# A change to a kernel

A Trainium2 kernel in raw Bass. Each change is traced through the code before it is run; then its result is given, and at the end why.

## The inputs

From the reference program:

~~~python
kernel_name = 'mk_conv_seq_d2_conv_nchw512_r2_a267be'
~~~

The reference program's inputs, by name, type and shape:

~~~text
x: float32 [8, 256, 32, 32]
L0_conv_gamma: float32 [256]
L0_conv_beta: float32 [256]
L0_conv_w_qkv: float32 [768, 256]
L0_conv_b_qkv: float32 [768]
L0_conv_w_proj: float32 [256, 256]
L0_conv_b_proj: float32 [256]
L1_conv_gn_w: float32 [256]
L1_conv_gn_b: float32 [256]
L1_conv_qkv_w: float32 [768, 256]
L1_conv_proj_w: float32 [256, 256]
L1_conv_proj_b: float32 [256]
~~~

## The kernel

This version passes the check below. Parts that the changes do not touch are left out, as marked.

~~~python
from contextlib import ExitStack
import numpy as np
import concourse.bass as bass
from concourse import mybir
F32 = mybir.dt.float32
F32R = mybir.dt.float32r
ALU = mybir.AluOpType
ACT = mybir.ActivationFunctionType
AX = mybir.AxisListType
LAYERS, B, C, S = 2, 8, 256, 1024
HEADS, GROUPS = 8, 32
EPS = 1e-5
HD = C // HEADS
SCALE = float(HD) ** -0.5
P = 128
CT = C // P
HG = HEADS // CT
NT = S // P
HALF = 512
NH = S // HALF
BLOCKS = LAYERS * B
SLOTS = BLOCKS * CT
UNITS = NH * NT * HG
KROWS = 3 * HD
MROW = KROWS
POOLED = 7
ADDS = POOLED - 1
POOLED_LAST = 4
QUARTERS = 2 * NH
STAGE_DMAS = 2 * 3
MAX_BANKS = 3
MAX_GROUP = HG * NH
LEAD = 4
AHEAD = NT * HG + LEAD
LATER = 1
PV_AT = 3
DENSE_AT = 1
SUMS_AT = 10
ROW_AT = 7
DIVIDE_AT = (1, 2, 2, 3)
BREAK_AT = 36
STATS_AT = (23, 26, 28, 33)
GN_AT = 51
NORMALISE_AT = (13, 17, 25, 29)
LOOP_FROM, LOOP_SLOTS = 1, 4
LOOPS = (SLOTS - 4) // LOOP_SLOTS
class Slot:
    def __init__(self, n, j, phase):
        self.n, self.j = n, j
        self.g = phase % 2
        self.qk = phase % 2
        self.v = (phase // 2) % 2
        self.phase = phase
def plain(n):
    return Slot(n, n // 2, n % 4)
def looped(i, k):
    return Slot(LOOP_SLOTS * i + LOOP_FROM + k, 2 * i + (LOOP_FROM + k) // 2, (LOOP_FROM + k) % 4)
def run_slots(eng, slot):
    slot(plain(0), first=True)
    with eng.Fori(0, LOOPS) as i:
        for k in range(LOOP_SLOTS):
            slot(looped(i, k))
    for n in range(LOOP_FROM + LOOPS * LOOP_SLOTS, SLOTS):
        slot(plain(n), has_next=n + 1 < SLOTS, has_second=n + 2 < SLOTS, has_third=n + 3 < SLOTS)
def max_unit_at(n, u):
    w = AHEAD + u
    return (n, w) if w < UNITS else (n + 1, w - UNITS)
def max_row_at(n, u):
    e = (AHEAD + u - ROW_AT) // MAX_GROUP
    return (n, e) if e < NT else (n + 1, e - NT)
def max_bank(u):
    if u < BREAK_AT:
        return u % MAX_BANKS
    return 1 if u == BREAK_AT else (u - 1) % MAX_BANKS
def attention_layers(nc, x, w_qkv, w_proj, pars, bias_v, bias_proj, ident_in, group_in, out):
    nc.disable_value_cache = True
    ctx = ExitStack()
    with ctx:
        def sb(name, shape, dt=F32):
            return ctx.enter_context(nc.sbuf_tensor(name, shape, dt))
        def bank(name):
            return ctx.enter_context(nc.psum_tensor(name, [P, HALF], F32))
        def sem(name):
            return ctx.enter_context(nc.semaphore(name))
        between = nc.dram_tensor("between", [B, CT, P, S], F32).ap()
# ... lines 86 to 90 left out
        ident = sb("ident", [P, P])
# ... lines 92 to 107 left out
        stage = {w: sb("stage_" + w, [P, S], F32R) for w in ("qh", "ql", "kh", "kl")}
        qs = [sb(f"qs{b}", [P, HG, S], F32R) for b in range(2)]
        ks = [sb(f"ks{b}", [P, HG, S], F32R) for b in range(2)]
        v = [sb(f"v{b}", [P, NT, C]) for b in range(2)]
        pt = [sb(f"pt{b}", [P, HG, HALF]) for b in range(4)]
        acc = [sb(f"acc{b}", [P, HG, HALF]) for b in range(NH)]
        raw_max = sb("raw_max", [P, 2, NT // NH, NH])
        neg_max = sb("neg_max", [P, 2, NT // NH])
        raw = sb("raw", [P, HALF])
        turned = sb("turned", [P, HALF])
        rden = sb("rden", [P, HALF // HD])
        att = sb("att", [P, CT, S])
        res = sb("res", [P, CT * NH, HALF])
# ... lines 121 to 124 left out
        ps_a = bank("ps_a")
# ... lines 126 to 130 left out
        stored = sem("stored")
        staged = [sem(f"staged_head{h}") for h in range(HG)]
# ... lines 133 to 143 left out
        qkl_done = sem("qkl_done")
# ... lines 145 to 147 left out
        proj_done = sem("proj_done")
        sm_ready = sem("sm_ready")
        max_done = sem("max_done")
        neg_done = sem("neg_done")
        mrow_ready = sem("mrow_ready")
        mrow_done = sem("mrow_done")
        st_ready = sem("st_ready")
        exp_done = sem("exp_done")
        pv_done = sem("pv_done")
# ... lines 157 to 164 left out
        def _(sp):
            def load_block(layer, src, image, parity):
                for ct in range(CT):
                    sp.dma_start(xn[parity][:, ct, :], src[image, ct]).then_inc(x_loaded, 16)
                sp.dma_start(par[:, parity, :], pars[layer]).then_inc(x_loaded, 16)
            def load_weights(layer):
                sp.dma_start(wq[:, :, :], w_qkv[layer]).then_inc(weights, 16)
                sp.dma_start(bv[:, :], bias_v[layer]).then_inc(weights, 16)
            def load_residual(layer, src, image):
                for ct in range(CT):
                    sp.dma_start(res[:, NH * ct:NH * ct + NH, :],
                                 src[image, ct].rearrange("p (h s) -> p h s", h=NH)).then_inc(res_loaded, 16)
                sp.dma_start(bp[:, :], bias_proj[layer]).then_inc(res_loaded, 16)
            def store_block(dst, j, image):
                for piece in range(CT * NH):
                    sp.wait_ge(proj_done, CT * NH * j + piece + 1)
                    h, ct = piece // CT, piece % CT
                    sp.dma_start(dst[image, ct][:, h * HALF:(h + 1) * HALF],
                                 res[:, NH * ct + h, :]).then_inc(stored, 16)
            def stage_slot(n, b):
                sp.wait_ge(qkl_done, 4 * n + 4)
                for h in range(HG):
                    for dst, parts in ((ks[b], ("kh", "kl", "kh")), (qs[b], ("qh", "qh", "ql"))):
                        for r, part in enumerate(parts):
                            sp.dma_start(dst[HD * r:HD * (r + 1), h, :].bitcast(F32),
                                         stage[part][HD * h:HD * (h + 1), :].bitcast(F32)).then_inc(staged[h], 16)
            load_block(0, x, 0, 0)
            sp.dma_start(group[:, :], group_in).then_inc(loaded, 16)
            sp.dma_start(ident[:, :], ident_in).then_inc(loaded, 16)
            load_weights(0)
            sp.wait_ge(x_loaded, 48)
            load_block(0, x, 1, 1)
            sp.dma_start(wp[:, :, :], w_proj[0]).then_inc(wproj_loaded, 16)
            stage_slot(0, 0)
            stage_slot(1, 1)
            def body(i, next_layer, done_layer):
                nsrc = x if next_layer == 0 else between
                dsrc, ddst = (x, between) if done_layer == 0 else (between, out)
                for k in range(LOOP_SLOTS):
                    s = looped(i, k)
                    if isinstance(i, int) and s.n == 2 * B - 2:
                        sp.wait_ge(qk_ready, 4 * 2 * B)
                        sp.wait_ge(v_done, 4 * B)
                        load_weights(1)
                        sp.wait_ge(weights, 64)
                    if s.g == 1:
                        sp.wait_ge(qkl_done, 4 * (2 * s.j + 2))
                        load_block(next_layer, nsrc, s.j + 2 - B * next_layer, s.v)
                    sp.wait_ge(st_ready, UNITS * s.n)
                    stage_slot(s.n + 1, 1 - s.qk)
                    if s.g == 1:
                        if not (isinstance(s.j, int) and s.j == 0):
                            sp.wait_ge(stored, 16 * CT * NH * s.j)
                        load_residual(done_layer, dsrc, s.j - B * done_layer)
                        continue
                    store_block(ddst, s.j - 1, s.j - 1 - B * done_layer)
                    if isinstance(i, int) and s.j == B:
                        sp.dma_start(wp[:, :, :], w_proj[1]).then_inc(wproj_loaded, 16)
                        sp.wait_ge(wproj_loaded, 32)
            turn = B // 2 - 1
            body(0, 0, 0)
# ... lines 226 to 228 left out
            with sp.Fori(turn + 1, LOOPS) as i:
                body(i, 1, 1)
            for n in range(LOOP_FROM + LOOPS * LOOP_SLOTS, SLOTS):
                s = plain(n)
                if n + 1 < SLOTS:
                    sp.wait_ge(st_ready, UNITS * n)
                    stage_slot(n + 1, 1 - s.qk)
                if s.g == 1:
                    sp.wait_ge(stored, 16 * CT * NH * s.j)
                    load_residual(1, between, s.j - B)
                else:
                    store_block(out, s.j - 1, s.j - 1 - B)
            store_block(out, BLOCKS - 1, B - 1)
            sp.wait_ge(stored, 16 * CT * NH * BLOCKS)
        @block.tensor
        def _(pe):
            def aux_free(mrows, sums, stats_done=None):
                if not (isinstance(mrows, int) and mrows == 0):
                    pe.wait_ge(mrow_done, mrows)
                if not (isinstance(sums, int) and sums == 0):
                    pe.wait_ge(norm_done, sums)
                if stats_done is not None:
                    pe.wait_ge(gm_done, stats_done)
            def scores_t(s, u):
                hf, t, h = u // (NT * HG), u // HG % NT, u % HG
                if not (isinstance(s.n, int) and UNITS * s.n + u < 2):
                    pe.wait_ge(exp_done, UNITS * s.n + u - 1)
                if t == 0:
                    pe.wait_ge(mrow_done, NT * s.n + HG * hf + h + 1)
                pe.matmul(ps_t[u % 2][:, :], ks[s.qk][0:KROWS + 1, h, t * P:(t + 1) * P],
                          qs[s.qk][0:KROWS + 1, h, hf * HALF:(hf + 1) * HALF],
                          start=True, stop=True).then_inc(st_ready, 1)
            def scores_for_max(slot_n, slot_qk, u):
                n, w = max_unit_at(slot_n, u)
                b = slot_qk if w >= AHEAD else 1 - slot_qk
                hf, h, t, kf = w // (NT * HG), w // MAX_GROUP % HG, w // NH % (NT // NH), w % NH
                if w % MAX_GROUP == 0 and hf == 0:
                    pe.wait_ge(staged[h], 16 * STAGE_DMAS * (n + 1))
                back = next(k for k in range(1, UNITS) if max_bank((u - k) % UNITS) == max_bank(u))
                if not isinstance(n, int) or UNITS * n + w >= back:
                    pe.wait_ge(max_done, UNITS * n + w - back + 1)
                c = hf * HALF + t * P
                pe.matmul(ps_m[max_bank(u)][:, :], qs[b][0:KROWS, h, c:c + P],
                          ks[b][0:KROWS, h, kf * HALF:(kf + 1) * HALF],
                          start=True, stop=True).then_inc(sm_ready, 1)
            def max_rows(n, e, sums, stats_done=None):
                pe.wait_ge(neg_done, NT * n + e + 1)
                aux_free(NT * n + e, sums, stats_done)
                for t in range(NT // NH):
                    mm = pe.matmul(ps_a[MROW:MROW + 1, t * P:(t + 1) * P], neg_max[:, e % 2, t:t + 1],
                                   ident[:, :], start=True, stop=True)
                mm.then_inc(mrow_ready, 1)
            def weighted_values(s, hf, t):
                half = NH * s.n + hf
                pe.wait_ge(exp_done, HG * (NT * half + t + 1))
                if t == 0:
                    if not (isinstance(half, int) and half == 0):
                        pe.wait_ge(raw_done, half)
                    if hf == 0:
                        pe.wait_ge(v_done, 4 * s.j + 4)
                for h in range(HG):
                    c = (s.g * HG + h) * HD
                    mm = pe.matmul(ps_v[HD * h:HD * (h + 1), :], v[s.v][:, t, c:c + HD],
                                   pt[t % 4][:, h, :], start=(t == 0), stop=(t == NT - 1))
                mm.then_inc(pv_done, 1)
            def sums(s, hf, mrows, pooled=POOLED):
                half = NH * s.n + hf
                pe.wait_ge(pool_added, ADDS * half + pooled - 1)
                aux_free(mrows, half)
                tiles = [pt[t % 4] for t in range(pooled, NT)] + [acc[hf]]
                for k, tile in enumerate(tiles):
                    for h in range(HG):
                        mm = pe.matmul(ps_a[HD * h:HD * (h + 1), :], ones[:, :], tile[:, h, :],
                                       start=(k == 0), stop=(k == len(tiles) - 1))
                mm.then_inc(sum_ready, 1)
            def project_qk(g, parity, r, kt, bank=ps_d):
                which, hf = r // NH, r % NH
                c = which * C + g * P
                mm = pe.matmul(bank[:, :], wq[:, kt, c:c + P], xn[parity][:, kt, hf * HALF:(hf + 1) * HALF],
                               start=(kt == 0), stop=(kt == CT - 1))
                if kt == CT - 1:
                    mm.then_inc(qk_ready, 1)
            def project_v(parity, r, t, bank=ps_d):
                for kt in range(CT):
                    mm = pe.matmul(bank[:, t * C:(t + 1) * C], xn[parity][:, kt, (2 * r + t) * P:(2 * r + t + 1) * P],
                                   wq[:, kt, 2 * C:3 * C], start=(kt == 0), stop=(kt == CT - 1))
                if t == 1:
                    mm.then_inc(v_ready, 1)
            def project_out(piece, kt):
                hf, ct = piece // CT, piece % CT
                mm = pe.matmul(ps_d[:, :], wp[:, kt, ct * P:(ct + 1) * P],
                               att[:, kt, hf * HALF:(hf + 1) * HALF], start=(kt == 0), stop=(kt == CT - 1))
                if kt == CT - 1:
                    mm.then_inc(proj_ready, 1)
            def group_stats(j, mrows, nsums):
                pe.wait_ge(mv_summed, j + 1)
                aux_free(mrows, nsums)
                mm = pe.matmul(ps_a[:, 0:2 * CT], group[:, :], channel_mv[:, :, :], start=True, stop=True)
                mm.then_inc(gm_ready, 1)
            def dense(s, u, first, has_next, has_second):
                step = u // HG
                r, part = step // 2 % 4, step % 2
                if step < UNITS // HG // 2:
                    if s.g == 0 and not first:
                        if part == 0:
                            if r == 0:
                                pe.wait_ge(qkl_done, 4 * (s.n + 1) + 4)
                            else:
                                pe.wait_ge(proj_done, 4 * (s.j - 1) + r)
                            pe.wait_ge(norm_done, NH * s.n - 1 + r // CT)
                        project_out(r, part)
                    if s.g == 1 and has_second:
                        if part == 0:
                            if r == 0:
                                pe.wait_ge(qkl_done, 4 * (s.n + 1) + 4)
                            else:
                                pe.wait_ge(v_done, 4 * (s.j + 1) + r)
                        project_v(1 - s.v, r, part)
                elif has_second:
                    if part == 0:
                        if r:
                            pe.wait_ge(qkl_done, 4 * (s.n + 2) + r)
                        elif s.g == 1:
                            pe.wait_ge(v_done, 4 * (s.j + 1) + 4)
                        else:
                            pe.wait_ge(xn_done, CT * NH * (s.j + 2))
                            if not first:
                                pe.wait_ge(proj_done, 4 * s.j)
                    project_qk(s.g, 1 - s.v, r, part)
                elif not has_next and step >= LAST_OUT:
                    piece, part = (step - LAST_OUT) // 2, (step - LAST_OUT) % 2
                    if part == 0:
                        pe.wait_ge(proj_done, 4 * s.j + piece)
                        pe.wait_ge(norm_done, NH * s.n + 1)
                    project_out(piece, part)
            def slot(s, first=False, has_next=True, has_second=True, has_third=True):
                prev = None if first else Slot(s.n - 1, s.j - (1 - s.g), (s.phase + 3) % 4)
                sums_before = NH * s.n - (not first)
                rows_before = NT * s.n + HG
                stats_done = None
                for u in range(UNITS):
                    scores_t(s, u)
                    if u % HG == DENSE_AT:
                        dense(s, u, first, has_next, has_second)
                    if has_next or AHEAD + u < UNITS:
                        scores_for_max(s.n, s.qk, u)
                    if u == SUMS_AT and not first:
                        sums(prev, NH - 1, rows_before)
                        sums_before = sums_before + 1
                    if u == SUMS_AT + UNITS // NH:
                        sums(s, 0, rows_before)
                        sums_before = sums_before + 1
                    if u % HG == PV_AT:
                        done = u // HG - 1
                        if done >= 0:
                            weighted_values(s, done // NT, done % NT)
                        elif not first:
                            weighted_values(prev, NH - 1, NT - 1)
                    if u % MAX_GROUP == ROW_AT and (has_next or max_row_at(0, u)[0] == 0):
                        max_rows(*max_row_at(s.n, u), sums_before, stats_done)
                        rows_before, stats_done = rows_before + 1, None
                    if s.g == 1 and has_third and u == GN_AT:
                        group_stats(s.j + 2, rows_before, sums_before)
                        stats_done = s.j + 3
            pe.wait_ge(loaded, 32)
            group_stats(0, 0, 0)
            pe.wait_ge(weights, 32)
            pe.wait_ge(wproj_loaded, 16)
            pe.wait_ge(xn_done, CT * NH)
# ... lines 398 to 400 left out
            for r in range(4):
                pe.wait_ge(qkl_done, r + 1)
                for t in range(2):
                    project_v(0, r, t, start_banks[r])
            group_stats(1, 0, 0)
            pe.wait_ge(v_done, 4)
            pe.wait_ge(ones_row_set, 2)
            for w in range(AHEAD):
                scores_for_max(-1, 1, w - AHEAD + UNITS)
                if w % MAX_GROUP == 0 and w // MAX_GROUP < 4:
                    r = w // MAX_GROUP
                    if r:
                        pe.wait_ge(qkl_done, 4 + r)
                    for kt in range(CT):
                        project_qk(1, 0, r, kt)
                if w % MAX_GROUP == 3 and w > MAX_GROUP:
                    max_rows(0, w // MAX_GROUP - 1, 0, 2)
            run_slots(pe, slot)
            last = plain(SLOTS - 1)
            weighted_values(last, NH - 1, NT - 1)
            sums(last, NH - 1, NT * SLOTS, POOLED_LAST)
            for piece in range(CT, CT * NH):
                pe.wait_ge(proj_done, 4 * (BLOCKS - 1) + piece)
                if piece == CT:
                    pe.wait_ge(norm_done, NH * SLOTS)
                for kt in range(CT):
                    project_out(piece, kt)
        @block.scalar
        def _(act):
            def exp(s, u):
# ... lines 431 to 433 left out
                if h == 0 and started:
                    act.wait_ge(pv_done, NT * half + t - 3)
                    if t >= 4:
                        act.wait_ge(pool_added, ADDS * half + max(1, t - 4))
                    elif t + 4 < POOLED:
                        act.wait_ge(pool_added, ADDS * (half - 1) + t + 4)
                    else:
                        act.wait_ge(sum_ready, half)
                act.wait_ge(st_ready, UNITS * s.n + u + 1)
                act.activation(pt[t % 4][:, h, :], ps_t[u % 2][:, :], ACT.Exp, scale=SCALE).then_inc(exp_done, 1)
            def max_row(n, b, e):
                hf, h = e // HG, e % HG
                act.wait_ge(mrow_ready, NT * n + e + 1)
                act.activation(qs[b][MROW:MROW + 1, h, hf * HALF:(hf + 1) * HALF], ps_a[MROW:MROW + 1, :],
                               ACT.Identity).then_inc(mrow_done, 1)
            def values_out(half):
                act.wait_ge(pv_done, NT * half + NT)
                if not (isinstance(half, int) and half == 0):
                    act.wait_ge(norm_done, half)
                act.activation(raw[:, :], ps_v[:, :], ACT.Identity).then_inc(raw_done, 1)
            def qk_high(n, g, parity, r, bank=ps_d):
                which, hf = r // NH, r % NH
                if r == 0 and not (isinstance(n, int) and n == 0):
                    for h in range(HG):
                        act.wait_ge(staged[h], 16 * STAGE_DMAS * n)
                act.wait_ge(qk_ready, 4 * n + r + 1)
                dst = stage["qh" if which == 0 else "kh"]
                act.activation(dst[:, hf * HALF:(hf + 1) * HALF], bank[:, :], ACT.Identity,
                               bias=par[:, parity, 4 + 2 * which + g:5 + 2 * which + g]).then_inc(qkh_done, 1)
            def group_stats_out(j):
                act.wait_ge(gm_ready, j + 1)
                act.activation(gm[:, :, :], ps_a[:, 0:2 * CT].rearrange("p (c k) -> p c k", c=CT),
                               ACT.Identity).then_inc(gm_done, 1)
            def normalise(j, parity, part):
                ct, cols = part // NH, slice(part % NH * HALF, (part % NH + 1) * HALF)
                act.wait_ge(gn_step, GN_STEPS * (j + 1))
                act.activation(xn[parity][:, ct, cols], xn[parity][:, ct, cols], ACT.Identity,
                               scale=gn_a[:, ct:ct + 1], bias=gn_c[:, ct:ct + 1]).then_inc(xn_done, 1)
            def slot(s, first=False, has_next=True, has_second=True, has_third=True):
                for u in range(UNITS):
                    exp(s, u)
                    if u == PV_AT + LATER and not first:
                        values_out(NH * s.n - 1)
                    if u == PV_AT + LATER + UNITS // NH:
                        values_out(NH * s.n)
                    if u % MAX_GROUP == ROW_AT and (has_next or max_row_at(0, u)[0] == 0):
                        n, e = max_row_at(s.n, u)
                        max_row(n, s.qk if e >= HG else 1 - s.qk, e)
                    if s.g == 1 and has_third and u == GN_AT + LATER:
                        group_stats_out(s.j + 2)
                    if s.g == 0 and has_second and not first and u in NORMALISE_AT:
                        normalise(s.j + 1, 1 - s.v, NORMALISE_AT.index(u))
                    if has_second and u >= UNITS // 2 and u % (2 * HG) == DENSE_AT + HG + LATER:
                        qk_high(s.n + 2, s.g, 1 - s.v, (u - UNITS // 2) // (2 * HG))
# ... lines 488 to 494 left out
                normalise(1, 1, part)
            for r in range(4):
                qk_high(1, 1, 0, r)
                if r:
                    max_row(0, 0, r - 1)
            max_row(0, 0, HG - 1)
            run_slots(act, slot)
            values_out(NH * SLOTS - 1)
        @block.vector
        def _(dve):
            def max_unit(slot_n, u):
                n, w = max_unit_at(slot_n, u)
                e, t, kf = w // MAX_GROUP, w // NH % (NT // NH), w % NH
                dve.wait_ge(sm_ready, UNITS * n + w + 1)
                if w % MAX_GROUP == 0 and not (isinstance(n, int) and NT * n + e < 2):
                    dve.wait_ge(neg_done, NT * n + e - 1)
                dve.tensor_reduce(raw_max[:, e % 2, t, kf:kf + 1], ps_m[max_bank(u)][:, :], AX.X, ALU.max)\
                   .then_inc(max_done, 1)
                if w % MAX_GROUP == MAX_GROUP - 1:
                    dve.wait_ge(max_done, UNITS * n + w + 1)
                    if not (isinstance(n, int) and NT * n + e < 2):
                        dve.wait_ge(mrow_ready, NT * n + e - 1)
                    dve.tensor_reduce(neg_max[:, e % 2, :], raw_max[:, e % 2, :, :], AX.X, ALU.max,
                                      negate=True).then_inc(neg_done, 1)
            def qk_low(n, g, parity, r, bank=ps_d):
                which, hf = r // NH, r % NH
                cols = slice(hf * HALF, (hf + 1) * HALF)
                hi, lo = (stage["qh"], stage["ql"]) if which == 0 else (stage["kh"], stage["kl"])
                dve.wait_ge(qkh_done, 4 * n + r + 1)
                dve.scalar_tensor_tensor(out=lo[:, cols], in0=bank[:, :],
                                         scalar=par[:, parity, 4 + 2 * which + g:5 + 2 * which + g],
                                         in1=hi[:, cols].bitcast(F32), op0=ALU.add,
                                         op1=ALU.subtract).then_inc(qkl_done, 1)
            def v_out(j, parity, r, bank=ps_d):
                dve.wait_ge(v_ready, 4 * j + r + 1)
                dve.tensor_tensor(v[parity][:, 2 * r:2 * r + 2, :], bank[:, :].rearrange("p (t c) -> p t c", t=2),
                                  bv[:, :].rearrange("p (t c) -> p t c", t=2), ALU.add).then_inc(v_done, 1)
            def channel_stats(j, parity, part):
                ct, hf = part // NH, part % NH
                if part == 0:
                    dve.wait_ge(x_loaded, 48 * (j + 1))
                dve.bn_stats(stats[:, ct, hf, :], xn[parity][:, ct, hf * HALF:(hf + 1) * HALF]).then_inc(bn_done, 1)
            def add_quarters(j):
                dve.wait_ge(mv_done, MV_STEPS * (j + 1))
                dve.tensor_reduce(channel_mv[:, :, :], mv[:, :, :, :].rearrange("p c q k -> p c k q"),
                                  AX.X, ALU.add).then_inc(mv_summed, 1)
            def divide(half, g, hf, step):
                if step == 0:
                    dve.wait_ge(sum_ready, half + 1)
                    dve.transpose(turned[:, :], ps_a[:, :]).then_inc(divide_step, 1)
                elif step == 1:
                    dve.wait_ge(divide_step, 3 * half + 1)
                    dve.reciprocal(rden[:, :], turned[:, 0:HALF:HD]).then_inc(divide_step, 1)
                elif step == 2:
                    dve.wait_ge(divide_step, 3 * half + 2)
                    dve.transpose(ps_a[:, :], rden[:, :].unsqueeze(2).to_broadcast([P, HALF // HD, HD]))\
                       .then_inc(divide_step, 1)
                else:
                    dve.wait_ge(raw_done, half + 1)
                    dve.wait_ge(divide_step, 3 * half + 3)
                    dve.tensor_tensor(att[:, g, hf * HALF:(hf + 1) * HALF], raw[:, :], ps_a[:, :],
                                      ALU.mult).then_inc(norm_done, 1)
            def project_out(j, piece):
                hf, ct = piece // CT, piece % CT
                if piece == 0:
                    dve.wait_ge(res_loaded, 48 * (j + 1))
                dve.wait_ge(proj_ready, 4 * j + piece + 1)
                r = res[:, NH * ct + hf, :]
                dve.scalar_tensor_tensor(out=r, in0=ps_d[:, :], scalar=bp[:, ct:ct + 1], in1=r,
                                         op0=ALU.add, op1=ALU.add).then_inc(proj_done, 1)
            def slot(s, first=False, has_next=True, has_second=True, has_third=True):
                for u in range(UNITS):
                    if u % (2 * HG) == DENSE_AT + HG + LATER:
                        r = u // (2 * HG) % 4
                        if u < UNITS // 2 and s.g == 0 and not first:
                            project_out(s.j - 1, r)
                        if u < UNITS // 2 and s.g == 1 and has_second:
                            v_out(s.j + 1, 1 - s.v, r)
                        if not has_next and (u - LATER) // HG > LAST_OUT:
                            project_out(s.j, ((u - LATER) // HG - LAST_OUT) // 2)
                    if has_second and u >= UNITS // 2 and u % (2 * HG) == DENSE_AT + HG + 2 * LATER:
                        qk_low(s.n + 2, s.g, 1 - s.v, (u - UNITS // 2) // (2 * HG))
                    if has_next or AHEAD + u < UNITS:
                        max_unit(s.n, u)
                    for step, at in enumerate(DIVIDE_AT):
                        if u == SUMS_AT + at and not first:
                            divide(NH * s.n - 1, 1 - s.g, NH - 1, step)
                        if u == SUMS_AT + UNITS // NH + at:
                            if s.g == 0 and not first and step == len(DIVIDE_AT) - 1:
                                dve.wait_ge(proj_ready, 4 * s.j)
                            divide(NH * s.n, s.g, 0, step)
                    if s.g == 1 and has_third and u in STATS_AT:
                        channel_stats(s.j + 2, s.v, STATS_AT.index(u))
                    if s.g == 1 and has_third and u == GN_AT - 1:
                        add_quarters(s.j + 2)
# ... lines 590 to 592 left out
            for r in range(4):
                qk_low(0, 0, 0, r, start_banks[r])
            dve.wait_ge(weights, 32)
            for r in range(4):
                v_out(0, 0, r, start_banks[r])
# ... lines 598 to 610 left out
        def _(pool):
            def mean_square(j):
                pool.wait_ge(bn_done, CT * NH * (j + 1))
                parts = stats[:, :, :, :].rearrange("p c h (o k) -> p c (h o) k", o=2)
                mean, m2 = parts[:, :, :, 1], parts[:, :, :, 2]
                pool.tensor_tensor(sq4[:, :, :], mean, mean, ALU.mult).then_inc(mv_done, 1)
                pool.tensor_tensor(mv[:, :, :, 1], m2, inv_count[:, :, :], ALU.mult).then_inc(mv_done, 1)
                pool.tensor_copy(mv[:, :, :, 0], mean).then_inc(mv_done, 1)
                pool.wait_ge(mv_done, MV_STEPS * j + 3)
                pool.tensor_tensor(mv[:, :, :, 1], mv[:, :, :, 1], sq4[:, :, :], ALU.add).then_inc(mv_done, 1)
            def scale_and_shift(j, parity):
                pool.wait_ge(gm_done, j + 1)
                step = [0]
                def then(ins):
                    ins.then_inc(gn_step, 1)
                    step[0] += 1
                    pool.wait_ge(gn_step, GN_STEPS * j + step[0])
                then(pool.tensor_tensor(sq[:, :], gm[:, :, 0], gm[:, :, 0], ALU.mult))
                then(pool.tensor_tensor(var[:, :], gm[:, :, 1], sq[:, :], ALU.subtract))
                then(pool.tensor_tensor(var[:, :], var[:, :], eps[:, :], ALU.add))
                then(pool.tensor_tensor(rstd[:, :], var[:, :], neg_half[:, :], ALU.pow))
                then(pool.tensor_tensor(gn_a[:, :], rstd[:, :], par[:, parity, 0:2], ALU.mult))
                then(pool.tensor_tensor(sq[:, :], gm[:, :, 0], gn_a[:, :], ALU.mult))
                then(pool.tensor_tensor(gn_c[:, :], par[:, parity, 2:4], sq[:, :], ALU.subtract))
            def add(half, hf, t):
                pool.wait_ge(exp_done, HG * (NT * half + t + 1))
                if t == 1:
                    if not (isinstance(half, int) and half < NH):
                        pool.wait_ge(sum_ready, half - 1)
                    a = pt[0]
                else:
                    pool.wait_ge(pool_added, ADDS * half + t - 1)
                    a = acc[hf]
                pool.tensor_tensor(acc[hf][:, :, :], a[:, :, :], pt[t % 4][:, :, :], ALU.add).then_inc(pool_added, 1)
            def slot(s, first=False, has_next=True, has_second=True, has_third=True):
                for hf in range(NH):
                    for t in range(1, POOLED if has_next or hf < NH - 1 else POOLED_LAST):
                        add(NH * s.n + hf, hf, t)
                        if s.g == 1 and has_third and hf == 1 and t == 1:
                            mean_square(s.j + 2)
                        if s.g == 1 and has_third and hf == 1 and t == 4:
                            scale_and_shift(s.j + 2, s.v)
            for tile, value in ((ones, 1.0), (neg_half, -0.5), (eps, EPS)):
                pool.memset(tile[:, :], value).then_inc(constants_set, 1)
            pool.memset(inv_count[:, :, :], QUARTERS / S).then_inc(constants_set, 1)
            pool.wait_ge(constants_set, 4)
            mean_square(0)
            scale_and_shift(0, 0)
            for b in range(2):
                pool.memset(ks[b][MROW:MROW + 1, :, :].bitcast(F32), 1.0).then_inc(ones_row_set, 1)
                pool.wait_ge(ones_row_set, b + 1)
            mean_square(1)
            scale_and_shift(1, 1)
            run_slots(pool, slot)
MV_STEPS = 4
GN_STEPS = 7
LAST_OUT = 12
_OUT = (B, C, 32, 32)
def kernel(x, L0_conv_gamma, L0_conv_beta, L0_conv_w_qkv, L0_conv_b_qkv, L0_conv_w_proj, L0_conv_b_proj,
# ... lines 670 to 672 left out
    def tiles(a):
        return np.ascontiguousarray(a.reshape(CT, P, -1).transpose(1, 0, 2))
    def qkv(w):
        return tiles(w.reshape(HEADS, 3, HD, C).transpose(3, 1, 0, 2).reshape(C, 3 * C))
    def columns(a):
        return a.reshape(CT, P).T
# ... lines 679 to 682 left out
    arrays = {
# ... lines 684 to 688 left out
        "bias_v_dram": np.stack([np.ascontiguousarray(np.broadcast_to(np.tile(bias[2], HALF // C), (P, HALF)))
# ... lines 690 to 696 left out
    args = [nc.dram_tensor(name, a.shape, F32, kind="ExternalInput").ap() for name, a in arrays.items()]
    out = nc.dram_tensor("out_dram", [B, CT, P, S], F32, kind="ExternalOutput").ap()
# ... lines 699 to 702 left out
~~~

## The check

Each version is built for the chip and then run in the instruction-level simulator with its race detector on. The run must end, and the outputs must be finite and agree with the reference within bounds. A version can fail by a data race, a semaphore race, a deadlock, NaN or inf, wrong values, a read of memory that it has not written, or a refusal by the build. The simulator fills memory that was never written with NaN and refuses most reads of bytes that still belong to an earlier tile. The race detector takes semaphore waits and drains, with what follows from them, as order. Queue order serves between TensorE's matmuls and transposes, except in the row-tile case below; on another engine it does not order a compute instruction's write after an earlier compute instruction's read, whatever the distance. It also counts as data races, when nothing orders them, two engines on one PSUM bank and 32-partition quadrant, reads included; two matmuls from different row tiles of one tiling mode into one bank and quadrant; and two Pool instructions in which different Q7 cores both read or both write the same 16 partitions, the cores being counted from each operand's start partition. A wait on an engine's compute instruction covers its earlier compute instructions. Most reads of SBUF or PSUM bytes last written under another tensor's name are refused, padding included.

## Change 1, to the kernel above

~~~diff
--- before.py
+++ after.py
@@ -28,6 +28,7 @@
 POOLED_LAST = 4
 QUARTERS = 2 * NH
 STAGE_DMAS = 2 * 3
+ROW_DMAS = 16 * (NT // NH)
 MAX_BANKS = 3
 MAX_GROUP = HG * NH
 LEAD = 4
@@ -36,7 +37,7 @@
 PV_AT = 3
 DENSE_AT = 1
 SUMS_AT = 10
-ROW_AT = 7
+ROWS_AT = 3
 DIVIDE_AT = (1, 2, 2, 3)
 BREAK_AT = 36
 STATS_AT = (23, 26, 28, 33)
@@ -65,9 +66,9 @@
 def max_unit_at(n, u):
     w = AHEAD + u
     return (n, w) if w < UNITS else (n + 1, w - UNITS)
-def max_row_at(n, u):
-    e = (AHEAD + u - ROW_AT) // MAX_GROUP
-    return (n, e) if e < NT else (n + 1, e - NT)
+def row_at(slot_n, u):
+    e = (AHEAD + u - ROWS_AT) // MAX_GROUP - 1
+    return NT * slot_n + e
 def max_bank(u):
     if u < BREAK_AT:
         return u % MAX_BANKS
@@ -112,7 +113,7 @@
         pt = [sb(f"pt{b}", [P, HG, HALF]) for b in range(4)]
         acc = [sb(f"acc{b}", [P, HG, HALF]) for b in range(NH)]
         raw_max = sb("raw_max", [P, 2, NT // NH, NH])
-        neg_max = sb("neg_max", [P, 2, NT // NH])
+        neg_max = sb("neg_max", [P, HG, NT // NH], F32R)
         raw = sb("raw", [P, HALF])
         turned = sb("turned", [P, HALF])
         rden = sb("rden", [P, HALF // HD])
@@ -149,8 +150,7 @@
         sm_ready = sem("sm_ready")
         max_done = sem("max_done")
         neg_done = sem("neg_done")
-        mrow_ready = sem("mrow_ready")
-        mrow_done = sem("mrow_done")
+        row_loaded = [sem(f"row_loaded_head{h}") for h in range(HG)]
         st_ready = sem("st_ready")
         exp_done = sem("exp_done")
         pv_done = sem("pv_done")
@@ -175,19 +175,31 @@
                     sp.dma_start(res[:, NH * ct:NH * ct + NH, :],
                                  src[image, ct].rearrange("p (h s) -> p h s", h=NH)).then_inc(res_loaded, 16)
                 sp.dma_start(bp[:, :], bias_proj[layer]).then_inc(res_loaded, 16)
-            def store_block(dst, j, image):
-                for piece in range(CT * NH):
-                    sp.wait_ge(proj_done, CT * NH * j + piece + 1)
-                    h, ct = piece // CT, piece % CT
-                    sp.dma_start(dst[image, ct][:, h * HALF:(h + 1) * HALF],
-                                 res[:, NH * ct + h, :]).then_inc(stored, 16)
-            def stage_slot(n, b):
-                sp.wait_ge(qkl_done, 4 * n + 4)
-                for h in range(HG):
-                    for dst, parts in ((ks[b], ("kh", "kl", "kh")), (qs[b], ("qh", "qh", "ql"))):
-                        for r, part in enumerate(parts):
-                            sp.dma_start(dst[HD * r:HD * (r + 1), h, :].bitcast(F32),
-                                         stage[part][HD * h:HD * (h + 1), :].bitcast(F32)).then_inc(staged[h], 16)
+            def store_piece(dst, j, image, piece):
+                sp.wait_ge(proj_done, CT * NH * j + piece + 1)
+                h, ct = piece // CT, piece % CT
+                sp.dma_start(dst[image, ct][:, h * HALF:(h + 1) * HALF],
+                             res[:, NH * ct + h, :]).then_inc(stored, 16)
+            def stage_head(n, b, h):
+                if h == 0:
+                    sp.wait_ge(qkl_done, 4 * n + 4)
+                for dst, parts in ((ks[b], ("kh", "kl", "kh")), (qs[b], ("qh", "qh", "ql"))):
+                    for r, part in enumerate(parts):
+                        sp.dma_start(dst[HD * r:HD * (r + 1), h, :].bitcast(F32),
+                                     stage[part][HD * h:HD * (h + 1), :].bitcast(F32)).then_inc(staged[h], 16)
+            def load_row(row, b, e):
+                hf, h = e // HG, e % HG
+                sp.wait_ge(neg_done, row + 1)
+                for t in range(NT // NH):
+                    c = hf * HALF + t * P
+                    sp.dma_start(qs[b][MROW:MROW + 1, h, c:c + P].bitcast(F32), neg_max[:, h, t:t + 1].bitcast(F32),
+                                 allow_slow_non_contiguous=True).then_inc(row_loaded[h], 16)
+            def slot_row(s, u, has_next=True):
+                e = row_at(0, u)
+                if e < NT:
+                    load_row(row_at(s.n, u), s.qk, e)
+                elif has_next:
+                    load_row(row_at(s.n, u), 1 - s.qk, e - NT)
             load_block(0, x, 0, 0)
             sp.dma_start(group[:, :], group_in).then_inc(loaded, 16)
             sp.dma_start(ident[:, :], ident_in).then_inc(loaded, 16)
@@ -195,10 +207,33 @@
             sp.wait_ge(x_loaded, 48)
             load_block(0, x, 1, 1)
             sp.dma_start(wp[:, :, :], w_proj[0]).then_inc(wproj_loaded, 16)
-            stage_slot(0, 0)
-            stage_slot(1, 1)
+            for h in range(HG):
+                stage_head(0, 0, h)
+            for e in range(HG - 1):
+                load_row(e, 0, e)
+            for h in range(HG):
+                stage_head(1, 1, h)
+            load_row(HG - 1, 0, HG - 1)
+            for u in range(ROWS_AT, UNITS, MAX_GROUP):
+                slot_row(plain(0), u)
+            def slot(s, next_layer=None, dsrc=None, ddst=None, done_layer=None, has_next=True):
+                if has_next:
+                    sp.wait_ge(st_ready, UNITS * s.n)
+                for u in range(0, UNITS, MAX_GROUP):
+                    if has_next and u < HG * MAX_GROUP:
+                        stage_head(s.n + 1, 1 - s.qk, u // MAX_GROUP)
+                    slot_row(s, u + ROWS_AT, has_next)
+                    piece = u // MAX_GROUP
+                    if s.g == 1 and piece == 0 and next_layer is not None:
+                        sp.wait_ge(qkl_done, 4 * (2 * s.j + 2))
+                        load_block(next_layer, x if next_layer == 0 else between, s.j + 2 - B * next_layer, s.v)
+                    if s.g == 1 and piece == 1:
+                        if not (isinstance(s.j, int) and s.j == 0):
+                            sp.wait_ge(stored, 16 * CT * NH * s.j)
+                        load_residual(done_layer, dsrc, s.j - B * done_layer)
+                    if s.g == 0 and piece < CT * NH:
+                        store_piece(ddst, s.j - 1, s.j - 1 - B * done_layer, piece)
             def body(i, next_layer, done_layer):
-                nsrc = x if next_layer == 0 else between
                 dsrc, ddst = (x, between) if done_layer == 0 else (between, out)
                 for k in range(LOOP_SLOTS):
                     s = looped(i, k)
@@ -207,18 +242,8 @@
                         sp.wait_ge(v_done, 4 * B)
                         load_weights(1)
                         sp.wait_ge(weights, 64)
-                    if s.g == 1:
-                        sp.wait_ge(qkl_done, 4 * (2 * s.j + 2))
-                        load_block(next_layer, nsrc, s.j + 2 - B * next_layer, s.v)
-                    sp.wait_ge(st_ready, UNITS * s.n)
-                    stage_slot(s.n + 1, 1 - s.qk)
-                    if s.g == 1:
-                        if not (isinstance(s.j, int) and s.j == 0):
-                            sp.wait_ge(stored, 16 * CT * NH * s.j)
-                        load_residual(done_layer, dsrc, s.j - B * done_layer)
-                        continue
-                    store_block(ddst, s.j - 1, s.j - 1 - B * done_layer)
-                    if isinstance(i, int) and s.j == B:
+                    slot(s, next_layer, dsrc, ddst, done_layer)
+                    if isinstance(i, int) and s.g == 0 and s.j == B:
                         sp.dma_start(wp[:, :, :], w_proj[1]).then_inc(wproj_loaded, 16)
                         sp.wait_ge(wproj_loaded, 32)
             turn = B // 2 - 1
@@ -229,22 +254,13 @@
             with sp.Fori(turn + 1, LOOPS) as i:
                 body(i, 1, 1)
             for n in range(LOOP_FROM + LOOPS * LOOP_SLOTS, SLOTS):
-                s = plain(n)
-                if n + 1 < SLOTS:
-                    sp.wait_ge(st_ready, UNITS * n)
-                    stage_slot(n + 1, 1 - s.qk)
-                if s.g == 1:
-                    sp.wait_ge(stored, 16 * CT * NH * s.j)
-                    load_residual(1, between, s.j - B)
-                else:
-                    store_block(out, s.j - 1, s.j - 1 - B)
-            store_block(out, BLOCKS - 1, B - 1)
+                slot(plain(n), None, between, out, 1, n + 1 < SLOTS)
+            for piece in range(CT * NH):
+                store_piece(out, BLOCKS - 1, B - 1, piece)
             sp.wait_ge(stored, 16 * CT * NH * BLOCKS)
         @block.tensor
         def _(pe):
-            def aux_free(mrows, sums, stats_done=None):
-                if not (isinstance(mrows, int) and mrows == 0):
-                    pe.wait_ge(mrow_done, mrows)
+            def aux_free(sums, stats_done=None):
                 if not (isinstance(sums, int) and sums == 0):
                     pe.wait_ge(norm_done, sums)
                 if stats_done is not None:
@@ -254,7 +270,7 @@
                 if not (isinstance(s.n, int) and UNITS * s.n + u < 2):
                     pe.wait_ge(exp_done, UNITS * s.n + u - 1)
                 if t == 0:
-                    pe.wait_ge(mrow_done, NT * s.n + HG * hf + h + 1)
+                    pe.wait_ge(row_loaded[h], ROW_DMAS * (NH * s.n + hf + 1))
                 pe.matmul(ps_t[u % 2][:, :], ks[s.qk][0:KROWS + 1, h, t * P:(t + 1) * P],
                           qs[s.qk][0:KROWS + 1, h, hf * HALF:(hf + 1) * HALF],
                           start=True, stop=True).then_inc(st_ready, 1)
@@ -271,13 +287,6 @@
                 pe.matmul(ps_m[max_bank(u)][:, :], qs[b][0:KROWS, h, c:c + P],
                           ks[b][0:KROWS, h, kf * HALF:(kf + 1) * HALF],
                           start=True, stop=True).then_inc(sm_ready, 1)
-            def max_rows(n, e, sums, stats_done=None):
-                pe.wait_ge(neg_done, NT * n + e + 1)
-                aux_free(NT * n + e, sums, stats_done)
-                for t in range(NT // NH):
-                    mm = pe.matmul(ps_a[MROW:MROW + 1, t * P:(t + 1) * P], neg_max[:, e % 2, t:t + 1],
-                                   ident[:, :], start=True, stop=True)
-                mm.then_inc(mrow_ready, 1)
             def weighted_values(s, hf, t):
                 half = NH * s.n + hf
                 pe.wait_ge(exp_done, HG * (NT * half + t + 1))
@@ -291,10 +300,10 @@
                     mm = pe.matmul(ps_v[HD * h:HD * (h + 1), :], v[s.v][:, t, c:c + HD],
                                    pt[t % 4][:, h, :], start=(t == 0), stop=(t == NT - 1))
                 mm.then_inc(pv_done, 1)
-            def sums(s, hf, mrows, pooled=POOLED):
+            def sums(s, hf, stats_done=None, pooled=POOLED):
                 half = NH * s.n + hf
                 pe.wait_ge(pool_added, ADDS * half + pooled - 1)
-                aux_free(mrows, half)
+                aux_free(half, stats_done)
                 tiles = [pt[t % 4] for t in range(pooled, NT)] + [acc[hf]]
                 for k, tile in enumerate(tiles):
                     for h in range(HG):
@@ -320,9 +329,9 @@
                                att[:, kt, hf * HALF:(hf + 1) * HALF], start=(kt == 0), stop=(kt == CT - 1))
                 if kt == CT - 1:
                     mm.then_inc(proj_ready, 1)
-            def group_stats(j, mrows, nsums):
+            def group_stats(j, nsums):
                 pe.wait_ge(mv_summed, j + 1)
-                aux_free(mrows, nsums)
+                aux_free(nsums)
                 mm = pe.matmul(ps_a[:, 0:2 * CT], group[:, :], channel_mv[:, :, :], start=True, stop=True)
                 mm.then_inc(gm_ready, 1)
             def dense(s, u, first, has_next, has_second):
@@ -364,8 +373,7 @@
             def slot(s, first=False, has_next=True, has_second=True, has_third=True):
                 prev = None if first else Slot(s.n - 1, s.j - (1 - s.g), (s.phase + 3) % 4)
                 sums_before = NH * s.n - (not first)
-                rows_before = NT * s.n + HG
-                stats_done = None
+                stats_done = s.j + 2 if s.g == 0 and not first and has_third else None
                 for u in range(UNITS):
                     scores_t(s, u)
                     if u % HG == DENSE_AT:
@@ -373,10 +381,10 @@
                     if has_next or AHEAD + u < UNITS:
                         scores_for_max(s.n, s.qk, u)
                     if u == SUMS_AT and not first:
-                        sums(prev, NH - 1, rows_before)
+                        sums(prev, NH - 1, stats_done)
                         sums_before = sums_before + 1
                     if u == SUMS_AT + UNITS // NH:
-                        sums(s, 0, rows_before)
+                        sums(s, 0)
                         sums_before = sums_before + 1
                     if u % HG == PV_AT:
                         done = u // HG - 1
@@ -384,14 +392,10 @@
                             weighted_values(s, done // NT, done % NT)
                         elif not first:
                             weighted_values(prev, NH - 1, NT - 1)
-                    if u % MAX_GROUP == ROW_AT and (has_next or max_row_at(0, u)[0] == 0):
-                        max_rows(*max_row_at(s.n, u), sums_before, stats_done)
-                        rows_before, stats_done = rows_before + 1, None
                     if s.g == 1 and has_third and u == GN_AT:
-                        group_stats(s.j + 2, rows_before, sums_before)
-                        stats_done = s.j + 3
+                        group_stats(s.j + 2, sums_before)
             pe.wait_ge(loaded, 32)
-            group_stats(0, 0, 0)
+            group_stats(0, 0)
             pe.wait_ge(weights, 32)
             pe.wait_ge(wproj_loaded, 16)
             pe.wait_ge(xn_done, CT * NH)
@@ -402,7 +406,7 @@
                 pe.wait_ge(qkl_done, r + 1)
                 for t in range(2):
                     project_v(0, r, t, start_banks[r])
-            group_stats(1, 0, 0)
+            group_stats(1, 0)
             pe.wait_ge(v_done, 4)
             pe.wait_ge(ones_row_set, 2)
             for w in range(AHEAD):
@@ -413,12 +417,10 @@
                         pe.wait_ge(qkl_done, 4 + r)
                     for kt in range(CT):
                         project_qk(1, 0, r, kt)
-                if w % MAX_GROUP == 3 and w > MAX_GROUP:
-                    max_rows(0, w // MAX_GROUP - 1, 0, 2)
             run_slots(pe, slot)
             last = plain(SLOTS - 1)
             weighted_values(last, NH - 1, NT - 1)
-            sums(last, NH - 1, NT * SLOTS, POOLED_LAST)
+            sums(last, NH - 1, None, POOLED_LAST)
             for piece in range(CT, CT * NH):
                 pe.wait_ge(proj_done, 4 * (BLOCKS - 1) + piece)
                 if piece == CT:
@@ -441,11 +443,6 @@
                         act.wait_ge(sum_ready, half)
                 act.wait_ge(st_ready, UNITS * s.n + u + 1)
                 act.activation(pt[t % 4][:, h, :], ps_t[u % 2][:, :], ACT.Exp, scale=SCALE).then_inc(exp_done, 1)
-            def max_row(n, b, e):
-                hf, h = e // HG, e % HG
-                act.wait_ge(mrow_ready, NT * n + e + 1)
-                act.activation(qs[b][MROW:MROW + 1, h, hf * HALF:(hf + 1) * HALF], ps_a[MROW:MROW + 1, :],
-                               ACT.Identity).then_inc(mrow_done, 1)
             def values_out(half):
                 act.wait_ge(pv_done, NT * half + NT)
                 if not (isinstance(half, int) and half == 0):
@@ -476,9 +473,6 @@
                         values_out(NH * s.n - 1)
                     if u == PV_AT + LATER + UNITS // NH:
                         values_out(NH * s.n)
-                    if u % MAX_GROUP == ROW_AT and (has_next or max_row_at(0, u)[0] == 0):
-                        n, e = max_row_at(s.n, u)
-                        max_row(n, s.qk if e >= HG else 1 - s.qk, e)
                     if s.g == 1 and has_third and u == GN_AT + LATER:
                         group_stats_out(s.j + 2)
                     if s.g == 0 and has_second and not first and u in NORMALISE_AT:
@@ -495,9 +489,6 @@
                 normalise(1, 1, part)
             for r in range(4):
                 qk_high(1, 1, 0, r)
-                if r:
-                    max_row(0, 0, r - 1)
-            max_row(0, 0, HG - 1)
             run_slots(act, slot)
             values_out(NH * SLOTS - 1)
         @block.vector
@@ -512,9 +503,9 @@
                    .then_inc(max_done, 1)
                 if w % MAX_GROUP == MAX_GROUP - 1:
                     dve.wait_ge(max_done, UNITS * n + w + 1)
-                    if not (isinstance(n, int) and NT * n + e < 2):
-                        dve.wait_ge(mrow_ready, NT * n + e - 1)
-                    dve.tensor_reduce(neg_max[:, e % 2, :], raw_max[:, e % 2, :, :], AX.X, ALU.max,
+                    if not (isinstance(n, int) and NT * n + e < HG):
+                        dve.wait_ge(row_loaded[e % HG], ROW_DMAS * (NH * n + e // HG))
+                    dve.tensor_reduce(neg_max[:, e % HG, :], raw_max[:, e % 2, :, :], AX.X, ALU.max,
                                       negate=True).then_inc(neg_done, 1)
             def qk_low(n, g, parity, r, bank=ps_d):
                 which, hf = r // NH, r % NH
~~~

### Trace

1. Hunks in order.
   - Constants: `ROW_DMAS = 16 * (NT // NH)` = 64; `ROWS_AT = 3` replaces `ROW_AT`; `row_at` replaces `max_row_at`.
   - `neg_max` becomes [P, 4, 4] F32R, indexed by head.
   - `mrow_ready` and `mrow_done` become four `row_loaded` semaphores.
   - SP: `store_piece`, `stage_head`, `load_row`, `slot_row`, a new start and a new `slot`, which the loop and the tail both use.
   - PE: `max_rows` goes, `aux_free` loses the row count, `scores_t` waits on `row_loaded[h]`, and `sums` takes `stats_done`.
   - ACT: `max_row` goes.
   - DVE: the `neg_max` write waits on `row_loaded[e % HG]`.

2. Row schedule. `AHEAD` = 8*4+4 = 36, `MAX_GROUP` = 8, `UNITS` = 64. `row_at(0, u)` = (33+u)//8 - 1. For u = 3, 11, 19, 27, 35, 43, 51, 59 it gives 3, 4, 5, 6, 7, 8, 9, 10. So slot n loads its own rows 3 to 7 and rows 0 to 2 of slot n+1, which is eight rows per slot. In steady state each row comes once: slot n ends at row 2 of n+1 and slot n+1 begins at its row 3.

3. First trip. The SP start runs `for e in range(HG - 1): load_row(e, 0, e)`, which is rows 0, 1, 2. It stages slot 1 and then runs `load_row(HG - 1, 0, HG - 1)`, which is row 3. Next comes `for u in range(ROWS_AT, UNITS, MAX_GROUP): slot_row(plain(0), u)`, whose first u is 3. There e = 36//8 - 1 = 3, `e < NT`, and the call is `load_row(3, 0, 3)`. Row 3 of slot 0 is therefore issued twice, with identical arguments.

4. Does anything order the two copies? `load_row` waits `neg_done >= row + 1`, which is 4 both times, so the second wait is already met. No wait on `row_loaded[3]` stands on SP. Both copies write `qs[0][96:97, 3, c:c+128]` for c = 0, 128, 256, 384, each of four DMAs being repeated four issues later. The Trainium skill's DMA page says that two DMAs through the same engine or queue are not ordered in their writes, and that only the completion semaphore orders them. Equal values do not order the writes. Eight unordered writes in four overlapping pairs result.

5. Counts after that. `row_loaded[3]` reaches 128 after slot 0's row 3, where the consumers expect 64. PE at u=3 of slot 0 waits 64*(0+0+1) = 64, which any mixture of the eight DMAs' increments can meet. DVE before `neg_max[:, 3, :]` for row 7 waits 64*(0+1) = 64 too, so it can overwrite the source while the second copy is being read. In a middle slot, n=5, PE wants 64*11 = 704, but rows 3 and 7 of slots 0 to 4 plus the extra copy already give 704, so row 3 of slot 5 need not have landed. These are further faults, met later than the double issue.

6. Is there a deadlock before row 3? Rows 0 to 2 need `neg_done` 3, so max units up to w=23. Their matmuls need `staged` for slot 0, which SP issued first. `stage_head(1, 1, 0)` waits `qkl_done` 8, whose last projection is made at w=24; its ACT side needs `qk_ready` and `staged` at 96, and both arrive. DVE's first reuse wait, for row 4, wants `row_loaded[0]` at 64, which row 0's load gives. Nothing stops SP from reaching both row 3 loads.

7. PSUM `ps_a` without the row matmuls. Removing `max_rows` also removes its `stats_done` wait. For the start's `group_stats(1, 0)`, the next writer is `sums(s, 0)` at u=42 of slot 0, with no `gm_done` wait of its own. PE has by then waited for `exp_done`, and ACT's exps follow `group_stats_out(1)`, so that read is covered. For a slot with g=0, j=2, `stats_done` = 4; `group_stats(3)` ran in the previous slot and `gm_done` reaches 4. At n=30 `has_third` is false and no statistics were made at n=29. These close.

8. `qs` reuse across slots. `load_row` for rows 0 to 2 of n+1 writes partition 96 of `qs[1 - s.qk]`, last read by `scores_t` of slot n-1. SP has waited `st_ready >= 64 * n`, so those matmuls are complete. `stage_head` writes partitions 0 to 95 under the same wait, disjoint from row 96. Closed.

9. SP order. In g=0 slots `store_piece` k follows row u = 8k+3, and projections finish near u = 5, 13, 21, 29, independently of the row that comes next. In g=1 slots `load_block` waits `qkl_done` for slots up to 2j+1, met in slot 2j-1. No cycle appears.

10. Operand legality. `neg_max[:, h, t:t+1]` is [128, 1] on SBUF and the destination is [1, 128], 128 four-byte elements each, bitcast to F32 on both sides and with `allow_slow_non_contiguous=True`. Dim 0 carries the partitions on each side. Whether the builder accepts differing shapes of equal count is not settled by the printed lines; the Trainium skill does not say. DVE writing F32R into SBUF is of the same kind as the stages.

11. Weighing. The duplicate row 3 is on every schedule: its second set of writes is issued straight after the first with no intervening wait that is unmet. The ambiguous `row_loaded[3] >= 64` wait is a semaphore race as well, but the overlapping writes come first in program order. A build refusal over the reshaping copy remains a smaller possibility. The forecast is a data race between the two loads of row 3 into `qs[0]`.

Verdict before the run: it fails with a data race (chance of passing: 6 in 100).

### Result

The version failed with a data race.

~~~text
RaceCondition: Single-core race (core 0)
WRITE(qs0) without proper synchronization with prior op WRITE(qs0) that updates row_loaded_head3 to 16, but this WRITE only waited on row_loaded_head3 >= 0. Both are SDMA packets (numbered per (queue, engine) ring, over the whole run, in the order their producers registered them): prior is packets on HWDGE queue of SP (qSPDynamicHW) engines 0,1,2,3,4,5,6,7,8,9,10,11,12,13,14,15 (#71 on engine 0); current is packets on HWDGE queue of SP (qSPDynamicHW) engines 0,1,2,3,4,5,6,7,8,9,10,11,12,13,14,15 (#75 on engine 0): same ring (engine 0), but no packet from #71 up to (not including) #75 carries D [cut]
Prior Instruction I-130 :  SP DMACopy wait:S[neg_done]>=4 out=[dt.float32@qs0_set+396288:[[4096, 1], [1, 128], [1, 1]]] in=[dt.float32@neg_max_set+12:[[16, 128], [1, 1], [1, 1]]] queue=qSPDynamicHW mode=Copy oob_is_err=True cce_op=AluOpType.bypass single_packet=False ant_dge_precooked=False  update:S[row_loaded_head3]+=16
Current Instruction I-135 :  SP DMACopy wait:S[neg_done]>=4 out=[dt.float32@qs0_set+396288:[[4096, 1], [1, 128], [1, 1]]] in=[dt.float32@neg_max_set+12:[[16, 128], [1, 1], [1, 1]]] queue=qSPDynamicHW mode=Copy oob_is_err=True cce_op=AluOpType.bypass single_packet=False ant_dge_precooked=False  update:S[row_loaded_head3]+=16
~~~

## Trying a fix

Steps 3 and 4 found this: I-130 (#71) is the explicit `load_row(HG - 1, 0, HG - 1)`, and I-135 (#75) is its repeat by `slot_row(plain(0), 3)`. Dropping the explicit call leaves one owner per row and also cures the counts of step 5.

~~~diff
--- before.py
+++ after.py
@@ -214,5 +214,4 @@
             for h in range(HG):
                 stage_head(1, 1, h)
-            load_row(HG - 1, 0, HG - 1)
             for u in range(ROWS_AT, UNITS, MAX_GROUP):
                 slot_row(plain(0), u)
~~~

Row 3 is then loaded once, after slot 1 is staged, so PE and DVE both count exactly 64 per row. The next load of a head follows DVE's wait on the previous one, which closes the semaphore race. The last slot skips rows beyond 7. Reuse of `qs`, `ps_a` and the stages recounts cleanly. What remains is an order hidden in left-out start lines, a modest risk. Chance of passing: 86 in 100.

The patched version passed the check.

The run confirms that one load of row 3 clears the race and that no second fault shows in the simulator; the patched version was not run on a chip. The patch cures the fault, adds no wait and keeps the whole schedule of the change. It leaves row 3 of a later slot, the last one apart, behind `sp.wait_ge(st_ready, UNITS * s.n)` and `stage_head`, so that load still cannot be issued during the slot before.

## Why change 1 failed

The deciding rule is in both the message and the Trainium skill's DMA page: a shared queue does not order two DMAs' writes; the completion semaphore does. Before the change no row was made twice: the start made rows 0 to 3, and `max_row_at` began at (36+7-7)//8 = 4. The pair alone carries equal bytes, but a chip can be harmed (not run), because the counts of step 5 run 64 ahead.

The trace in hindsight. Step 3 decided it, and step 4's "repeated four issues later" agrees with the ring entries. Step 5's second fault is real in the failing code: 10*64 + 64 = 704 at n = 5. The patched version lacks it, since row 7's load waits `neg_done` >= 8, and DVE reaches that only after `row_loaded[3]` >= 64 from row 3 alone. Step 10's doubt is settled: the build took the [128, 1] to [1, 128] copy. Step 7's claim that the exps follow `group_stats_out(1)` rested on left-out start lines.

To carry over. When a start section issues the first few items and a loop formula continues them, compute the formula's first index and compare it with the last item already issued. Sharing a queue does not order a DMA that writes bytes an earlier DMA writes: issue it after the earlier one's full completion count, through a wait on its semaphore, or through a wait on something that itself follows such a wait.
